# A change to a kernel

A Trainium2 kernel in raw Bass. Each change is traced through the code before it is run; then its result is given, and at the end why.

## The inputs

From the reference program:

~~~python
kernel_name = 'mk_seq_preln_d2_jaxref_r4_36dde3'
~~~

The reference program's inputs, by name, type and shape:

~~~text
L0_attn_x: float32 [4, 1024, 256]
L0_attn_Wq: float32 [256, 1024]
L0_attn_Wk: float32 [256, 1024]
L0_attn_Wv: float32 [256, 1024]
L0_attn_Wbeta: float32 [256, 16]
L0_attn_b_beta: float32 [16]
L0_attn_Wout: float32 [1024, 256]
L0_ffn_Wr: float32 [256, 8]
L0_ffn_W1: float32 [8, 256, 1024]
L0_ffn_W2: float32 [8, 1024, 256]
L1_attn_q_w: float32 [16, 64, 256]
L1_attn_q_b: float32 [16, 1, 64]
L1_attn_k_w: float32 [16, 64, 256]
L1_attn_k_b: float32 [16, 1, 64]
L1_attn_v_w: float32 [16, 64, 256]
L1_attn_v_b: float32 [16, 1, 64]
L1_attn_l_w: float32 [256, 1024]
L1_attn_l_b: float32 [1, 256]
L1_ffn_gate_w: float32 [256, 8]
L1_ffn_gate_b: float32 [8]
L1_ffn_w1: float32 [8, 256, 1024]
L1_ffn_b1: float32 [8, 1024]
L1_ffn_w2: float32 [8, 1024, 256]
L1_ffn_b2: float32 [8, 256]
~~~

## The kernel

This version passes the check below. Parts that the changes do not touch are left out, as marked.

~~~python
import numpy as np
from contextlib import ExitStack
import concourse.bass as bass
from concourse import mybir
F32 = mybir.dt.float32
BF16 = mybir.dt.bfloat16
I32 = mybir.dt.int32
U32 = mybir.dt.uint32
ALU = mybir.AluOpType
ACT = mybir.ActivationFunctionType
AX = mybir.AxisListType
P = 128
B, S, D = 4, 1024, 256
H, DH = 16, 64
HP = H // 2
KD = D // P
C = 64
NCH = S // C
LEVELS = 6
LN_EPS = 1e-5
NORM_EPS = 1e-12
SQ_EPS = NORM_EPS * NORM_EPS
C_ID = 0
C_ID2 = C_ID + P
C_LVL = C_ID2 + C
C_CAUSAL = C_LVL + LEVELS * C
C_TRI = C_CAUSAL + C
C_ONE = C_TRI + P
C_EXP = C_ONE + P
C_RANK = C_EXP + 8
C_ALL = C_RANK + 8
def shape_constants():
    c = np.zeros((P, C_ALL), np.float32)
    row = np.arange(P)[:, None]
    c[:, C_ID:C_ID + P] = row == np.arange(P)[None]
    s, t = row % C, np.arange(C)[None]
    c[:, C_ID2:C_ID2 + C] = s == t
    for l in range(LEVELS):
        same = (s >> (l + 1)) == (t >> (l + 1))
        c[:, C_LVL + l * C:C_LVL + (l + 1) * C] = same & ((t >> l) % 2 == 1) & ((s >> l) % 2 == 0)
    c[:, C_CAUSAL:C_CAUSAL + C] = -1.0 * (s <= t)
    c[:, C_TRI:C_TRI + P] = row <= np.arange(P)[None]
    c[:, C_ONE:C_ONE + P] = 1.0
    c[:, C_EXP:C_EXP + 8] = np.arange(8)[None]
    c[:, C_RANK:C_RANK + 8] = 8 - np.arange(8)[None]
    return c
# ... lines 47 to 52 stand in the diff
    def __call__(self, *values):
        for reg, value in zip(self.regs, values):
            self.eng.reg_mov(reg, value)
        return self.regs[:len(values)]
def delta_layer(nc, consts, x, Wq, Wk, Wv, Wbeta, b_beta, Wout, x1):
    held = []
    with ExitStack() as ctx:
        def sb(name, shape, dt=F32):
            return ctx.enter_context(nc.sbuf_tensor("dl_" + name, shape, dt))
        def sem(name):
# ... lines 63 to 68 stand in the diff
        wbeta = sb("wbeta", [P, KD, H])
        bbeta = sb("bbeta", [P, HP])
        x_ln = sb("x_ln", [P, 2, D])
        x_res = sb("x_res", [P, 2, D])
        y = sb("y", [P, 2, D])
        bn = sb("bn", [P, 2, 6])
        mv = sb("mv", [P, 2, 2])
        std = sb("std", [P, 2])
# ... lines 77 to 83 stand in the diff
        beta = sb("beta", [P, B, HP])
        sq = sb("sq", [P, 2, HP, DH])
        ss = sb("ss", [P, B, HP])
        ssc = sb("ssc", [P, B, HP])
        kn = sb("kn", [P, B, HP])
        rkn = sb("rkn", [P, B, HP])
        K = sb("K", [P, B, HP, DH])
        V = sb("V", [P, B, HP, DH])
        QT = sb("QT", [P, HP, B, C])
        KT = sb("KT", [P, B, HP, C])
        PT = sb("PT", [P, B, HP, C])
        G = sb("G", [P, 2, HP, C])
        BT = sb("BT", [P, 2, LEVELS, HP, C])
        T = sb("T", [P, 2, HP, C])
        TT = sb("TT", [P, B, HP, C])
        X = sb("X", [P, 2, HP, C])
        N = sb("N", [P, B, HP, DH])
        R = sb("R", [P, B, HP, DH])
# ... lines 102 to 108 stand in the diff
        k_ps, sq_ok, ss_ok, ssc_ok, kn_ok, rkn_ok, k_ok = map(
            sem, ("k_ps", "sq_ok", "ss_ok", "ssc_ok", "kn_ok", "rkn_ok", "k_ok"))
        v_ps, v_ok, q_ps, q_ok, kt_ps, kt_ok = map(sem, ("v_ps", "v_ok", "q_ps", "q_ok", "kt_ps", "kt_ok"))
        g_ps, g_ok, p_ps, p_ok, bt_ok = map(sem, ("g_ps", "g_ok", "p_ps", "p_ok", "bt_ok"))
        x_ps, xx_ok, tx_ps, t_ok, xt2_ps, tt_ok = map(sem, ("x_ps", "xx_ok", "tx_ps", "t_ok", "xt2_ps", "tt_ok"))
# ... lines 114 to 131 stand in the diff
            for h in range(2):
                sp.dma_start(bbeta[C * h:C * h + C, :], b_beta.rearrange("(a h) -> h a", h=2)[h:h + 1, :]
                             .broadcast_to([C, HP]), allow_slow_non_contiguous=True).then_inc(weights, 16)
# ... lines 135 to 282 stand in the diff
            def pairs(out, lhsT, rhs):
                for a in range(HP):
                    for h in range(2):
# ... lines 286 to 410 stand in the diff
NT = B * S // P
GT = 4
def expert_layer(nc, name, consts, x, Wr, br, W1, b1, W2, b2, cap, keeps_dropped, out, slots, answers):
    nrow = cap // P if cap % P == 0 else 2
    rp = cap // nrow
    nhalf = 2 if cap > 512 else 1
    half = cap // nhalf
    FT = F // P
    biased = b1 is not None
    last_slot = E_N * cap - 1
    held = []
    with ExitStack() as ctx:
        def sb(n, shape, dt=F32):
            return ctx.enter_context(nc.sbuf_tensor(f"{name}_{n}", shape, dt))
        def sem(n):
            held.append(nc.alloc_semaphore(name=f"{name}_{n}"))
            return held[-1]
        bank = [ctx.enter_context(nc.psum_tensor(f"{name}_bank{i}", [P, 512], F32)) for i in range(8)]
        cst = sb("cst", [P, C_ALL])
        wr = sb("wr", [P, KD, E_N])
        bias_r = sb("bias_r", [P, E_N])
        x_all = sb("x_all", [P, NT, D])
        xn_all = sb("xn_all", [P, NT, D])
        xn = sb("xn", [P, GT, D])
        bn = sb("bn", [P, GT, 6])
        mv = sb("mv", [P, GT, 2])
        eps = sb("eps", [P, 1])
        std = sb("std", [P, GT])
        rstd = sb("rstd", [P, GT])
        xT = sb("xT", [P, GT, KD, P])
# ... lines 441 to 448 left out
        zero = sb("zero", [P, 4 * D])
        w1 = sb("w1", [P, 2, KD, F])
        w2 = sb("w2", [P, 2, FT, D])
        rows = sb("rows", [rp, 2, nrow, D])
        rowsT = sb("rowsT", [P, KD, cap])
# ... lines 454 to 459 left out
        const_in, x_in, zeroed, zero_ok, eps_ok = map(sem, ("const_in", "x_in", "zeroed", "zero_ok", "eps_ok"))
        w_in = [sem("w_in0"), sem("w_in1")]
        stats, moments, std_ok, rstd_ok, xn_ok, xn_kept, xT_ps, xT_ok, lg_ps, lg_ok = map(
            sem, ("stats", "moments", "std_ok", "rstd_ok", "xn_ok", "xn_kept", "xT_ps", "xT_ok", "lg_ps", "lg_ok"))
        chain, ex_ok, once_ok, count_ps, slot_ok = map(sem, ("chain", "ex_ok", "once_ok", "count_ps", "slot_ok"))
        sent = sem("sent")
        rows_in, rT_ps, rT_ok, h_ps, h_act, h_dve, a_ps, a_ok, a_out = map(
            sem, ("rows_in", "rT_ps", "rT_ok", "h_ps", "h_act", "h_dve", "a_ps", "a_ok", "a_out"))
        mixed, out_ok, stored = map(sem, ("mixed", "out_ok", "stored"))
        fetched = [sem(f"fetched{g}") for g in range(NT // GT)]
        ident = cst[:, C_ID:C_ID + P]
# ... lines 471 to 482 left out
        def _(sp):
            sp.dma_start(cst[:], consts).then_inc(const_in, 16)
            sp.dma_start(wr[:], Wr.rearrange("(k p) n -> p k n", p=P)).then_inc(const_in, 16)
            if biased:
                sp.dma_start(bias_r[:], br.unsqueeze(0).broadcast_to([P, E_N])).then_inc(const_in, 16)
                sp.dma_start(b2_sb[:], b2.unsqueeze(0)).then_inc(const_in, 16)
                sp.dma_start(b1_sb[:], b1.rearrange("e (f p) -> p e f", p=P),
                             allow_slow_non_contiguous=True).then_inc(const_in, 16)
            with sp.Fori(0, NT // GT) as g:
                sp.wait_ge(x_in, g * 16)
# ... lines 493 to 726 left out
TB = S // P
def attention_layer(nc, consts, x, WqT, WkT, WvT, bq, bk, bv, WoT, bo, out):
    QH = S // 512
    UNITS = 2 * TB
    held = []
    with ExitStack() as ctx:
        def sb(n, shape, dt=F32):
            return ctx.enter_context(nc.sbuf_tensor(f"at_{n}", shape, dt))
        def sem(n):
            held.append(nc.alloc_semaphore(name=f"at_{n}"))
            return held[-1]
        score = [ctx.enter_context(nc.psum_tensor(f"at_score{i}", [P, S], F32)) for i in range(2)]
        mix = ctx.enter_context(nc.psum_tensor("at_mix", [P, S], F32))
        bank = [ctx.enter_context(nc.psum_tensor(f"at_bank{i}", [P, 512], F32)) for i in range(2)]
        cst = sb("cst", [P, C_ONE + P])
# ... lines 742 to 747 left out
        xn = sb("xn", [P, TB, D])
        bn = sb("bn", [P, TB, 6])
        mv = sb("mv", [P, TB, 2])
        eps = sb("eps", [P, 1])
        std = sb("std", [P, TB])
        rstd = sb("rstd", [P, TB])
        xT = sb("xT", [P, KD, S])
        Q = sb("Q", [P, 2, S])
        K = sb("K", [P, S])
        V = sb("V", [P, TB, P])
# ... lines 758 to 762 left out
        const_in, zero_ok, x_in = map(sem, ("const_in", "zero_ok", "x_in"))
        y_out = sem("y_out")
        w_in = [sem("w_in0"), sem("w_in1")]
        stats, moments, std_ok, rstd_ok, xn_ok, xT_ps, xT_ok = map(
            sem, ("stats", "moments", "std_ok", "rstd_ok", "xn_ok", "xT_ps", "xT_ok"))
        q_ps, q_ok, k_ps, k_ok, v_ps, v_ok = map(sem, ("q_ps", "q_ok", "k_ps", "k_ok", "v_ps", "v_ok"))
        s_ps, top_ok, ntop_ok, e_ok, rsum_ok, vs_ok, c_ps, ct_ok = map(
            sem, ("s_ps", "top_ok", "ntop_ok", "e_ok", "rsum_ok", "vs_ok", "c_ps", "ct_ok"))
        o_ps, y_ok = sem("o_ps"), sem("y_ok")
        ident = cst[:, C_ID:C_ID + P]
# ... lines 773 to 975 left out
    x1, x2, x3 = (scratch(n, [B, S, D]) for n in ("x1", "x2", "x3"))
# ... lines 977 to 1007 left out
~~~

## The check

Each version is built for the chip and then run in the instruction-level simulator with its race detector on. The run must end, and the outputs must be finite and agree with the reference within bounds. A version can fail by a data race, a semaphore race, a deadlock, NaN or inf, wrong values, a read of memory that it has not written, or a refusal by the build. The simulator fills memory that was never written with NaN and refuses most reads of bytes that still belong to an earlier tile. The race detector takes semaphore waits and drains, with what follows from them, as order. Queue order serves between TensorE's matmuls and transposes, except in the row-tile case below; on another engine it does not order a compute instruction's write after an earlier compute instruction's read, whatever the distance. It also counts as data races, when nothing orders them, two engines on one PSUM bank and 32-partition quadrant, reads included; two matmuls from different row tiles of one tiling mode into one bank and quadrant; and two Pool instructions in which different Q7 cores both read or both write the same 16 partitions, the cores being counted from each operand's start partition. A wait on an engine's compute instruction covers its earlier compute instructions. Most reads of SBUF or PSUM bytes last written under another tensor's name are refused, padding included.

## Change 1, to the kernel above

~~~diff
--- before.py
+++ after.py
@@ -47,6 +47,11 @@
 def clear(nc, held):
     nc.clear_and_free_semaphores(held)
     nc.all_engine_barrier()
+START = 1
+def start_counts(nc, held):
+    for s in held:
+        nc.sync.sem_inc(s, START)
+    nc.all_engine_barrier()
 class Counts:
     def __init__(self, eng, name, n=3):
         self.eng, self.regs = eng, [eng.alloc_register(f"{name}_count{i}") for i in range(n)]
@@ -63,6 +68,10 @@
             held.append(nc.alloc_semaphore(name="dl_" + name))
             return held[-1]
         bank = [ctx.enter_context(nc.psum_tensor(f"dl_bank{i}", [P, 512], F32)) for i in range(8)]
+        BG, BP, BX, BTX, BXT = (0, 1), (2, 3), (0, 1), (2, 3), (4, 5)
+        BXN, BBETA = 6, (2, 7)
+        BK, BV, BQ, BKT = ((0, 1), (6, 7)), ((3, 4), (6, 7)), ((5, 2), (6, 7)), ((0, 1), (6, 7))
+        BR, BU, BO, BN, BY = (6, 7), (6, 7), 6, 7, 6
         cst = sb("cst", [P, C_TRI])
         wq, wk, wv = (sb(n, [P, KD, H * DH]) for n in ("wq", "wk", "wv"))
         wout = sb("wout", [P, HP, D])
@@ -77,7 +86,7 @@
         eps = sb("eps", [P, 1])
         rstd = sb("rstd", [P, 2])
         xn = sb("xn", [P, 2, D])
-        xc = sb("xc", [P, KD, B * C])
+        xc = sb("xc", [P, 2, KD, P])
         z = sb("z", [P, B, HP])
         ez = sb("ez", [P, B, HP])
         ez1 = sb("ez1", [P, B, HP])
@@ -102,7 +111,7 @@
         U = sb("U", [P, B, HP, DH])
         OT = sb("OT", [P, HP, B, C])
         weights, state0 = sem("weights"), sem("state0")
-        x_in, r_in, stored = sem("x_in"), sem("r_in"), sem("stored")
+        x_in, r_in, stored = ([sem(f"{n}{u}") for u in range(2)] for n in ("x_in", "r_in", "stored"))
         stats, moments, std_ok, rstd_ok, xn_ok, xt_ps, xc_ok = map(
             sem, ("stats", "moments", "std_ok", "rstd_ok", "xn_ok", "xt_ps", "xc_ok"))
         beta_ps, z_ok, ez_ok, ez1_ok, beta_ok = map(sem, ("beta_ps", "z_ok", "ez_ok", "ez1_ok", "beta_ok"))
@@ -114,18 +123,38 @@
         r_ps, r_ok, u_ps, u_ok, o_ps, o_ok, n_ps, n_ok = map(
             sem, ("r_ps", "r_ok", "u_ps", "u_ok", "o_ps", "o_ok", "n_ps", "n_ok"))
         y_ps, y_ok = sem("y_ps"), sem("y_ok")
+        start_counts(nc, held)
         ident = cst[:, C_ID:C_ID + P]
         ident2 = cst[:, C_ID2:C_ID2 + C]
         N_WEIGHTS = 8
+        ALL_WEIGHTS = 16 * N_WEIGHTS + START
+        def x_count(f, l, j):
+            return f * (2 * LEVELS) + (2 * l + j + 1)
+        def t_count(f, l, j):
+            return f * (2 * (LEVELS - 1)) + (2 * l + j + 1)
+        def tx_count(f, l, j):
+            return f * (2 * (LEVELS - 2)) + (2 * (l - 1) + j + 1)
+        def xx_count(f, l, j):
+            return f * (2 * (LEVELS - 1)) + (2 * (l - 1) + j + 1)
         def over_pairs(m):
             return m.unsqueeze(1).broadcast_to([P, HP, C])
         def over_cols(v):
             return v.unsqueeze(2).broadcast_to([P, HP, C])
         def grid(b):
             return bank[b][:].rearrange("p (a c) -> p a c", a=HP)
+        def steps(eng, front, body):
+            front(0, 0)
+            with eng.Fori(0, NCH - 1) as c:
+                body(c, False)
+            body(NCH - 1, True)
         block = ctx.enter_context(nc.Block())
         @block.sync
         def _(sp):
+            def load(dst, c, u, done):
+                for h in range(2):
+                    sp.dma_start(dst[C * h:C * h + C, u], x[2 * u + h, bass.ts(c, C), :]).then_inc(done[u], 16)
+            load(x_ln, 0, 0, x_in)
+            load(x_ln, 0, 1, x_in)
             sp.dma_start(cst[:], consts[:, 0:C_TRI]).then_inc(weights, 16)
             sp.dma_start(wk[:], Wk.rearrange("(k p) n -> p k n", p=P)).then_inc(weights, 16)
             sp.dma_start(wbeta[:], Wbeta.rearrange("(k p) n -> p k n", p=P)).then_inc(weights, 16)
@@ -135,148 +164,276 @@
             sp.dma_start(wv[:], Wv.rearrange("(k p) n -> p k n", p=P)).then_inc(weights, 16)
             sp.dma_start(wq[:], Wq.rearrange("(k p) n -> p k n", p=P)).then_inc(weights, 16)
             sp.dma_start(wout[:], Wout.rearrange("(a p) n -> p a n", p=P)).then_inc(weights, 16)
-            with sp.Fori(0, NCH) as c:
-                sp.wait_ge(xn_ok, c * 2)
-                for h in range(2):
-                    sp.dma_start(x_ln[C * h:C * h + C],
-                                 x[h::2, bass.ts(c, C), :].rearrange("b t d -> t b d")).then_inc(x_in, 16)
-                sp.wait_ge(y_ok, c)
-                for h in range(2):
-                    sp.dma_start(x_res[C * h:C * h + C],
-                                 x[h::2, bass.ts(c, C), :].rearrange("b t d -> t b d")).then_inc(r_in, 16)
+            def body(c, last):
+                for u in range(2):
+                    sp.wait_ge(y_ok, c * 2 + (max(u - 1, 0) + START))
+                    load(x_res, c, u, r_in)
+                for u in range(0 if last else 2):
+                    sp.wait_ge(xn_ok, c * 2 + (u + 1 + START))
+                    load(x_ln, c + 1, u, x_in)
+                for u in range(2):
+                    sp.wait_ge(y_ok, c * 2 + (u + 1 + START))
+                    for h in range(2):
+                        sp.dma_start(x1[2 * u + h, bass.ts(c, C), :], y[C * h:C * h + C, u]).then_inc(stored[u], 16)
+            with sp.Fori(0, NCH - 1) as c:
+                body(c, False)
+            body(NCH - 1, True)
+            for u in range(2):
+                sp.wait_ge(stored[u], NCH * 32 + START)
         @block.gpsimd
         def _(pool):
-            pool.wait_ge(weights, 16 * N_WEIGHTS)
-            with pool.Fori(0, NCH) as c:
-                for b in range(B):
-                    j = b % 2
-                    pool.wait_ge(g_ok, c * 4 + b + 1)
-                    pool.wait_ge(x_ps, (c * 4 + max(b - 2, 0)) * LEVELS + (LEVELS if b >= 2 else 0))
-                    for l in range(LEVELS):
-                        m = cst[:, C_LVL + l * C:C_LVL + (l + 1) * C]
+            pool.wait_ge(weights, ALL_WEIGHTS)
+            with pool.Fori(0, 2 * NCH) as f:
+                pool.wait_ge(x_ps, f * (2 * LEVELS) + START)
+                for l in range(LEVELS):
+                    m = cst[:, C_LVL + l * C:C_LVL + (l + 1) * C]
+                    for j in range(2):
+                        if l == 0:
+                            pool.wait_ge(g_ok, f * 2 + (j + 1 + START))
                         pool.tensor_tensor(BT[:, j, l], G[:, j], over_pairs(m), ALU.mult).then_inc(bt_ok, 1)
-                pool.wait_ge(y_ok, c + 1)
-                for h in range(2):
-                    pool.dma_start(x1[h::2, bass.ts(c, C), :].rearrange("b t d -> t b d"),
-                                   y[C * h:C * h + C]).then_inc(stored, 16)
-            pool.wait_ge(stored, NCH * 32)
         @block.scalar
         def _(act):
-            counts = Counts(act, "dl")
-            with act.Fori(0, NCH) as c:
-                act.wait_ge(moments, c * 2 + 2)
-                act.activation(std[:], mv[:, :, 1], ACT.Sqrt, bias=eps[:, 0:1]).then_inc(std_ok, 1)
-                act.wait_ge(xt_ps, c + 1)
-                act.activation(xc[:].rearrange("p k t -> p (k t)"), bank[1][:], ACT.Copy).then_inc(xc_ok, 1)
-                act.wait_ge(z_ok, c + 1)
-                act.activation(ez[:], z[:], ACT.Exp, scale=-1.0).then_inc(ez_ok, 1)
-                for b in range(B):
-                    act.wait_ge(k_ps, c * 4 + b + 1)
-                    if b >= 2:
-                        act.wait_ge(ss_ok, c * 4 + b - 1)
-                    act.activation(sq[:, b % 2], grid(b), ACT.Square).then_inc(sq_ok, 1)
-                act.wait_ge(ssc_ok, c + 1)
-                act.activation(kn[:], ssc[:], ACT.Sqrt).then_inc(kn_ok, 1)
-                for b in range(B):
-                    act.wait_ge(v_ps, c * 4 + b + 1)
-                    act.activation(V[:, b], grid(4 + b), ACT.Copy).then_inc(v_ok, 1)
-                for q in range(4):
-                    act.wait_ge(q_ps, c * 4 + q + 1)
-                    act.activation(QT[:, 2 * q:2 * q + 2].rearrange("p a b t -> p (a b t)"), bank[4 + q][:],
-                                   ACT.Copy, scale=-1.0).then_inc(q_ok, 1)
-                for b in range(B):
-                    act.wait_ge(kt_ps, c * 4 + b + 1)
-                    act.activation(KT[:, b], grid(b), ACT.Copy).then_inc(kt_ok, 1)
-                for lanes in ((0, 1), (2, 3)):
-                    for l in range(1, LEVELS):
-                        for b in lanes:
-                            act.wait_ge(x_ps, (c * 4 + lanes[0]) * LEVELS + 2 * l + b % 2 + 1)
-                            act.activation(X[:, b % 2], grid(b % 2), ACT.Copy).then_inc(xx_ok, 1)
-                for b in range(B):
-                    act.wait_ge(o_ps, c * 4 + b + 1)
-                    act.activation(OT[:, :, b], grid(b), ACT.Copy).then_inc(o_ok, 1)
+            def ln_std(c, u):
+                act.wait_ge(moments, c * 2 + (u + 1 + START))
+                act.activation(std[:, u:u + 1], mv[:, u, 1:2], ACT.Sqrt, bias=eps[:, 0:1]).then_inc(std_ok, 1)
+            def keep_xc(c, u):
+                act.wait_ge(xt_ps, c * 2 + (u + 1 + START))
+                act.activation(xc[:, u].rearrange("p k t -> p (k t)"), bank[BXN][:, 0:KD * P], ACT.Copy
+                               ).then_inc(xc_ok, 1)
+            def exp_z(c, u):
+                act.wait_ge(z_ok, c * 2 + (u + 1 + START))
+                act.activation(ez[:, 2 * u:2 * u + 2], z[:, 2 * u:2 * u + 2], ACT.Exp, scale=-1.0).then_inc(ez_ok, 1)
+            def square_k(c, u, j):
+                b = 2 * u + j
+                act.wait_ge(k_ps, c * 4 + (b + 1 + START))
+                act.wait_ge(ss_ok, c * 4 + (2 * u + START))
+                act.activation(sq[:, j], grid(BK[u][j]), ACT.Square).then_inc(sq_ok, 1)
+            def sqrt_k(c, u):
+                act.wait_ge(ssc_ok, c * 2 + (u + 1 + START))
+                act.activation(kn[:, 2 * u:2 * u + 2], ssc[:, 2 * u:2 * u + 2], ACT.Sqrt).then_inc(kn_ok, 1)
+            def keep_v(c, u, j):
+                act.wait_ge(v_ps, c * 4 + (2 * u + j + 1 + START))
+                act.activation(V[:, 2 * u + j], grid(BV[u][j]), ACT.Copy).then_inc(v_ok, 1)
+            def keep_q(c, u, q):
+                act.wait_ge(q_ps, c * 4 + (2 * u + q + 1 + START))
+                act.activation(QT[:, 4 * q:4 * q + 4, 2 * u:2 * u + 2].rearrange("p a b t -> p a (b t)"),
+                               bank[BQ[u][q]][:].rearrange("p (a t) -> p a t", a=4), ACT.Copy, scale=-1.0
+                               ).then_inc(q_ok, 1)
+            def keep_kt(c, u, j):
+                act.wait_ge(kt_ps, c * 4 + (2 * u + j + 1 + START))
+                act.activation(KT[:, 2 * u + j], grid(BKT[u][j]), ACT.Copy).then_inc(kt_ok, 1)
+            def keep_o(c, u, j):
+                act.wait_ge(o_ps, c * 4 + (2 * u + j + 1 + START))
+                act.activation(OT[:, :, 2 * u + j], grid(BO), ACT.Copy).then_inc(o_ok, 1)
+            def inverse(c, u, slot):
+                f = c * 2 + u
+                slot(0)
+                for l in range(LEVELS):
+                    for j in range(2 if l else 0):
+                        act.wait_ge(x_ps, x_count(f, l, j) + START)
+                        act.activation(X[:, j], grid(BX[j]), ACT.Copy).then_inc(xx_ok, 1)
+                    slot(2 * l + 1)
+                    slot(2 * l + 2)
+            def front(c, u, s=None):
+                if s in (None, 0):
+                    ln_std(c, u)
+                if s in (None, 2):
+                    keep_xc(c, u)
+                if s in (None, 3):
+                    square_k(c, u, 0)
+                if s in (None, 4):
+                    square_k(c, u, 1)
+                    exp_z(c, u)
+                if s in (None, 5):
+                    sqrt_k(c, u)
+                if s in (None, 6):
+                    keep_v(c, u, 0)
+                if s in (None, 7):
+                    keep_v(c, u, 1)
+                if s in (None, 8):
+                    keep_q(c, u, 0)
+                if s in (None, 9):
+                    keep_q(c, u, 1)
+                if s in (None, 10):
+                    keep_kt(c, u, 0)
+                if s in (None, 11):
+                    keep_kt(c, u, 1)
+            def body(c, last):
+                inverse(c, 0, lambda s: front(c, 1, s))
+                def with_state(s):
+                    if s == 3:
+                        keep_o(c, 0, 0)
+                    if s == 4:
+                        keep_o(c, 0, 1)
+                    if not last:
+                        if s == 8:
+                            ln_std(c + 1, 0)
+                        if s == 12:
+                            keep_xc(c + 1, 0)
+                inverse(c, 1, with_state)
+                if not last:
+                    square_k(c + 1, 0, 0)
+                    square_k(c + 1, 0, 1)
+                    exp_z(c + 1, 0)
+                keep_o(c, 1, 0)
+                if not last:
+                    sqrt_k(c + 1, 0)
+                    keep_v(c + 1, 0, 0)
+                    keep_v(c + 1, 0, 1)
+                keep_o(c, 1, 1)
+                if not last:
+                    keep_q(c + 1, 0, 0)
+                    keep_q(c + 1, 0, 1)
+                    keep_kt(c + 1, 0, 0)
+                    keep_kt(c + 1, 0, 1)
+            act.wait_ge(state0, 2 + START)
+            steps(act, front, body)
         @block.vector
         def _(dve):
             counts = Counts(dve, "dl")
+            def ln_stats(c, u):
+                dve.wait_ge(x_in[u], c * 32 + (32 + START))
+                dve.bn_stats(bn[:, u], x_ln[:, u]).then_inc(stats, 1)
+                at = counts(c * 2 + (u + 1 + START))
+                dve.wait_ge(weights, ALL_WEIGHTS)
+                dve.wait_ge(stats, at[0])
+                dve.bn_aggr(mv[:, u], bn[:, u]).then_inc(moments, 1)
+            def ln_apply(c, u):
+                dve.wait_ge(std_ok, c * 2 + (u + 1 + START))
+                dve.reciprocal(rstd[:, u:u + 1], std[:, u:u + 1]).then_inc(rstd_ok, 1)
+                dve.wait_ge(rstd_ok, c * 2 + (u + 1 + START))
+                dve.tensor_scalar(xn[:, u], x_ln[:, u], mv[:, u, 0:1], rstd[:, u:u + 1],
+                                  ALU.subtract, ALU.mult).then_inc(xn_ok, 1)
+            def rates_z(c, u):
+                dve.wait_ge(beta_ps, c * 2 + (u + 1 + START))
+                dve.tensor_tensor(z[:, 2 * u:2 * u + 2],
+                                  bank[BBETA[u]][:, 0:2 * HP].rearrange("p (j a) -> p j a", j=2),
+                                  bbeta[:].unsqueeze(1).broadcast_to([P, 2, HP]), ALU.add).then_inc(z_ok, 1)
+            def rates(c, u):
+                lanes = slice(2 * u, 2 * u + 2)
+                dve.wait_ge(ez_ok, c * 2 + (u + 1 + START))
+                dve.tensor_scalar(ez1[:, lanes], ez[:, lanes], 1.0, None, ALU.add).then_inc(ez1_ok, 1)
+                dve.wait_ge(ez1_ok, c * 2 + (u + 1 + START))
+                dve.reciprocal(beta[:, lanes], ez1[:, lanes]).then_inc(beta_ok, 1)
+            def sum_squares(c, u, j):
+                dve.wait_ge(sq_ok, c * 4 + (2 * u + j + 1 + START))
+                dve.tensor_reduce(ss[:, 2 * u + j], sq[:, j], AX.X, ALU.add).then_inc(ss_ok, 1)
+            def floor_squares(c, u):
+                lanes = slice(2 * u, 2 * u + 2)
+                dve.wait_ge(ss_ok, c * 4 + (2 * u + 2 + START))
+                dve.tensor_scalar(ssc[:, lanes], ss[:, lanes], SQ_EPS, None, ALU.max).then_inc(ssc_ok, 1)
+            def keys(c, u):
+                lanes = slice(2 * u, 2 * u + 2)
+                dve.wait_ge(kn_ok, c * 2 + (u + 1 + START))
+                dve.reciprocal(rkn[:, lanes], kn[:, lanes]).then_inc(rkn_ok, 1)
+                dve.wait_ge(rkn_ok, c * 2 + (u + 1 + START))
+                for j in range(2):
+                    b = 2 * u + j
+                    dve.tensor_tensor(K[:, b], grid(BK[u][j]), over_cols(rkn[:, b]), ALU.mult).then_inc(k_ok, 1)
+            def inverse(c, u, slot):
+                f = c * 2 + u
+                dve.wait_ge(beta_ok, f + (1 + START))
+                for j in range(2):
+                    dve.wait_ge(g_ps, f * 2 + (j + 1 + START))
+                    dve.wait_ge(bt_ok, f * (2 * LEVELS) + START)
+                    dve.tensor_tensor(G[:, j], grid(BG[j]), over_cols(beta[:, 2 * u + j]), ALU.mult).then_inc(g_ok, 1)
+                for j in range(2):
+                    dve.wait_ge(p_ps, f * 2 + (j + 1 + START))
+                    dve.tensor_tensor(PT[:, 2 * u + j], grid(BP[j]), over_pairs(cst[:, C_CAUSAL:C_CAUSAL + C]),
+                                      ALU.mult).then_inc(p_ok, 1)
+                slot(0)
+                for j in range(2):
+                    dve.wait_ge(bt_ok, x_count(f, 0, j) + START)
+                    dve.tensor_tensor(TT[:, 2 * u + j], over_pairs(ident2), BT[:, j, 0], ALU.subtract
+                                      ).then_inc(tt_ok, 1)
+                for j in range(2):
+                    dve.wait_ge(x_ps, x_count(f, 0, j) + START)
+                    dve.tensor_tensor(T[:, j], over_pairs(ident2), grid(BX[j]), ALU.subtract).then_inc(t_ok, 1)
+                slot(1)
+                slot(2)
+                for l in range(1, LEVELS):
+                    slot(2 * l + 1)
+                    for j in range(2):
+                        b = 2 * u + j
+                        if l < LEVELS - 1:
+                            dve.wait_ge(tx_ps, tx_count(f, l, j) + START)
+                            dve.wait_ge(t_ok, t_count(f, l - 1, j) + START)
+                            dve.tensor_tensor(T[:, j], T[:, j], grid(BTX[j]), ALU.subtract).then_inc(t_ok, 1)
+                        dve.wait_ge(xt2_ps, xx_count(f, l, j) + START)
+                        dve.wait_ge(tt_ok, x_count(f, l - 1, j) + START)
+                        dve.tensor_tensor(TT[:, b], TT[:, b], grid(BXT[j]), ALU.subtract).then_inc(tt_ok, 1)
+                    slot(2 * l + 2)
+            def add_v(c, u, j):
+                b = 2 * u + j
+                dve.wait_ge(r_ps, c * 4 + (b + 1 + START))
+                dve.tensor_tensor(R[:, b], grid(BR[j]), V[:, b], ALU.add).then_inc(r_ok, 1)
+            def scale_u(c, u, j):
+                b = 2 * u + j
+                dve.wait_ge(u_ps, c * 4 + (b + 1 + START))
+                dve.tensor_tensor(U[:, b], grid(BU[j]), over_cols(beta[:, b]), ALU.mult).then_inc(u_ok, 1)
+            def new_state(c, u, j):
+                b = 2 * u + j
+                dve.wait_ge(n_ps, c * 4 + (b + 1 + START))
+                dve.tensor_tensor(N[:, b], N[:, b], grid(BN), ALU.subtract).then_inc(n_ok, 1)
+            def residual(c, u):
+                dve.wait_ge(y_ps, c * 2 + (u + 1 + START))
+                dve.wait_ge(r_in[u], c * 32 + (32 + START))
+                dve.wait_ge(stored[u], c * 32 + START)
+                dve.tensor_tensor(y[:, u], bank[BY][:, 0:D], x_res[:, u], ALU.add).then_inc(y_ok, 1)
+            def front(c, u, s=None):
+                if s in (None, 0):
+                    ln_stats(c, u)
+                if s in (None, 1):
+                    ln_apply(c, u)
+                if s in (None, 3):
+                    rates_z(c, u)
+                    sum_squares(c, u, 0)
+                if s in (None, 4):
+                    sum_squares(c, u, 1)
+                    floor_squares(c, u)
+                    rates(c, u)
+                if s in (None, 5):
+                    keys(c, u)
+            def body(c, last):
+                inverse(c, 0, lambda s: front(c, 1, s))
+                def with_state(s):
+                    if s == 0:
+                        add_v(c, 0, 0)
+                        add_v(c, 0, 1)
+                    if s == 1:
+                        scale_u(c, 0, 0)
+                        scale_u(c, 0, 1)
+                    if s == 3:
+                        new_state(c, 0, 0)
+                    if s == 4:
+                        new_state(c, 0, 1)
+                    if s == 6:
+                        residual(c, 0)
+                    if not last:
+                        if s == 8:
+                            ln_stats(c + 1, 0)
+                        if s == 9:
+                            ln_apply(c + 1, 0)
+                inverse(c, 1, with_state)
+                add_v(c, 1, 0)
+                add_v(c, 1, 1)
+                if not last:
+                    rates_z(c + 1, 0)
+                    sum_squares(c + 1, 0, 0)
+                scale_u(c, 1, 0)
+                scale_u(c, 1, 1)
+                if not last:
+                    sum_squares(c + 1, 0, 1)
+                    floor_squares(c + 1, 0)
+                    rates(c + 1, 0)
+                    keys(c + 1, 0)
+                new_state(c, 1, 0)
+                new_state(c, 1, 1)
+                residual(c, 1)
             dve.memset(N[:], 0.0).then_inc(state0, 1)
             dve.memset(eps[:], LN_EPS).then_inc(state0, 1)
-            dve.wait_ge(weights, 16 * N_WEIGHTS)
-            with dve.Fori(0, NCH) as c:
-                dve.wait_ge(x_in, c * 32 + 32)
-                for u in range(2):
-                    dve.bn_stats(bn[:, u], x_ln[:, u]).then_inc(stats, 1)
-                for u in range(2):
-                    at = counts(c * 2 + u + 1)
-                    dve.wait_ge(weights, 16 * N_WEIGHTS)
-                    dve.wait_ge(stats, at[0])
-                    dve.bn_aggr(mv[:, u], bn[:, u]).then_inc(moments, 1)
-                dve.wait_ge(std_ok, c + 1)
-                dve.reciprocal(rstd[:], std[:]).then_inc(rstd_ok, 1)
-                dve.wait_ge(rstd_ok, c + 1)
-                for u in range(2):
-                    dve.tensor_scalar(xn[:, u], x_ln[:, u], mv[:, u, 0:1], rstd[:, u:u + 1],
-                                      ALU.subtract, ALU.mult).then_inc(xn_ok, 1)
-                dve.wait_ge(beta_ps, c + 1)
-                dve.tensor_tensor(z[:], bank[7][:, 0:B * HP].rearrange("p (b a) -> p b a", b=B),
-                                  bbeta[:].unsqueeze(1).broadcast_to([P, B, HP]), ALU.add).then_inc(z_ok, 1)
-                dve.wait_ge(ez_ok, c + 1)
-                dve.tensor_scalar(ez1[:], ez[:], 1.0, None, ALU.add).then_inc(ez1_ok, 1)
-                dve.wait_ge(ez1_ok, c + 1)
-                dve.reciprocal(beta[:], ez1[:]).then_inc(beta_ok, 1)
-                for b in range(B):
-                    dve.wait_ge(sq_ok, c * 4 + b + 1)
-                    dve.tensor_reduce(ss[:, b], sq[:, b % 2], AX.X, ALU.add).then_inc(ss_ok, 1)
-                dve.wait_ge(ss_ok, c * 4 + 4)
-                dve.tensor_scalar(ssc[:], ss[:], SQ_EPS, None, ALU.max).then_inc(ssc_ok, 1)
-                dve.wait_ge(kn_ok, c + 1)
-                dve.reciprocal(rkn[:], kn[:]).then_inc(rkn_ok, 1)
-                dve.wait_ge(rkn_ok, c + 1)
-                for b in range(B):
-                    dve.tensor_tensor(K[:, b], grid(b), over_cols(rkn[:, b]), ALU.mult).then_inc(k_ok, 1)
-                dve.wait_ge(beta_ok, c + 1)
-                for lanes in ((0, 1), (2, 3)):
-                    for b in lanes:
-                        j = b % 2
-                        dve.wait_ge(g_ps, c * 4 + b + 1)
-                        if b >= 2:
-                            dve.wait_ge(bt_ok, (c * 4 + b - 1) * LEVELS)
-                        dve.tensor_tensor(G[:, j], grid(j), over_cols(beta[:, b]), ALU.mult).then_inc(g_ok, 1)
-                    for b in lanes:
-                        j = b % 2
-                        dve.wait_ge(p_ps, c * 4 + b + 1)
-                        dve.tensor_tensor(PT[:, b], grid(6 + j), over_pairs(cst[:, C_CAUSAL:C_CAUSAL + C]),
-                                          ALU.mult).then_inc(p_ok, 1)
-                    for b in lanes:
-                        j = b % 2
-                        dve.wait_ge(bt_ok, (c * 4 + b) * LEVELS + 1)
-                        dve.tensor_tensor(TT[:, b], over_pairs(ident2), BT[:, j, 0], ALU.subtract).then_inc(tt_ok, 1)
-                        dve.wait_ge(x_ps, (c * 4 + lanes[0]) * LEVELS + j + 1)
-                        dve.tensor_tensor(T[:, j], over_pairs(ident2), grid(j), ALU.subtract).then_inc(t_ok, 1)
-                    for l in range(1, LEVELS):
-                        for b in lanes:
-                            j = b % 2
-                            n = (c * 4 + lanes[0]) * LEVELS + 2 * l + j
-                            if l < LEVELS - 1:
-                                dve.wait_ge(tx_ps, (c * 4 + lanes[0]) * (LEVELS - 2) + 2 * (l - 1) + j + 1)
-                                dve.wait_ge(t_ok, (c * 4 + lanes[0]) * (LEVELS - 1) + 2 * l + j - 1)
-                                dve.tensor_tensor(T[:, j], T[:, j], grid(2 + j), ALU.subtract).then_inc(t_ok, 1)
-                            dve.wait_ge(xt2_ps, (c * 4 + lanes[0]) * (LEVELS - 1) + 2 * (l - 1) + j + 1)
-                            dve.wait_ge(tt_ok, n - 1)
-                            dve.tensor_tensor(TT[:, b], TT[:, b], grid(4 + j), ALU.subtract).then_inc(tt_ok, 1)
-                for b in range(B):
-                    dve.wait_ge(r_ps, c * 4 + b + 1)
-                    dve.tensor_tensor(R[:, b], grid(b), V[:, b], ALU.add).then_inc(r_ok, 1)
-                for b in range(B):
-                    dve.wait_ge(u_ps, c * 4 + b + 1)
-                    dve.tensor_tensor(U[:, b], grid(4 + b), over_cols(beta[:, b]), ALU.mult).then_inc(u_ok, 1)
-                for b in range(B):
-                    dve.wait_ge(n_ps, c * 4 + b + 1)
-                    dve.tensor_tensor(N[:, b], N[:, b], grid(4 + b), ALU.subtract).then_inc(n_ok, 1)
-                dve.wait_ge(y_ps, c + 1)
-                dve.wait_ge(r_in, c * 32 + 32)
-                dve.wait_ge(stored, c * 32)
-                dve.tensor_tensor(y[:].rearrange("p u d -> p (u d)"), bank[0][:],
-                                  x_res[:].rearrange("p u d -> p (u d)"), ALU.add).then_inc(y_ok, 1)
+            dve.wait_ge(weights, ALL_WEIGHTS)
+            steps(dve, front, body)
         @block.tensor
         def _(pe):
             counts = Counts(pe, "dl")
@@ -286,125 +443,203 @@
                         rows = slice(C * h, C * h + C)
                         last = pe.matmul(out[rows, a], lhsT(rows, a), rhs(rows, a), start=True, stop=True)
                 return last
-            def natural(out, w, b):
+            def natural(out, w, u, j):
                 wh = w[:].rearrange("p k (a h d) -> p k h a d", h=2, d=DH)
                 for k in range(KD):
                     for h in range(2):
-                        last = pe.matmul(out[C * h:C * h + C], xc[:, k, C * b:C * b + C], wh[:, k, h],
+                        last = pe.matmul(out[C * h:C * h + C], xc[:, u, k, C * j:C * j + C], wh[:, k, h],
                                          start=(k == 0), stop=(k == KD - 1))
                 return last
-            pe.wait_ge(weights, 16 * N_WEIGHTS)
-            pe.wait_ge(state0, 2)
-            with pe.Fori(0, NCH) as c:
-                for u in range(2):
-                    pe.wait_ge(xn_ok, c * 2 + u + 1)
-                    for k in range(KD):
-                        last = pe.transpose(bank[1][:, k * 256 + u * P:k * 256 + u * P + P],
-                                            xn[:, u, k * P:k * P + P], ident)
+            def turn_x(c, u):
+                at = counts(c * 2 + (u + 1 + START), c * 2 + (u + START))
+                pe.wait_ge(weights, ALL_WEIGHTS)
+                pe.wait_ge(xn_ok, at[0])
+                if u == 1:
+                    pe.wait_ge(kt_ok, c * 4 + (2 + START))
+                pe.wait_ge(y_ok, at[1])
+                for k in range(KD):
+                    last = pe.transpose(bank[BXN][:, k * P:(k + 1) * P], xn[:, u, k * P:(k + 1) * P], ident)
                 last.then_inc(xt_ps, 1)
-                pe.wait_ge(xc_ok, c + 1)
-                pe.wait_ge(n_ok, c * 4)
-                pe.wait_ge(y_ok, c)
+            def rates(c, u):
+                pe.wait_ge(xc_ok, c * 2 + (u + 1 + START))
                 wbh = wbeta[:].rearrange("p k (a h) -> p k h a", h=2)
-                for b in range(B):
+                for j in range(2):
                     for h in range(2):
                         for k in range(KD):
-                            last = pe.matmul(bank[7][C * h:C * h + C, b * HP:(b + 1) * HP],
-                                             xc[:, k, C * b:C * b + C], wbh[:, k, h],
+                            last = pe.matmul(bank[BBETA[u]][C * h:C * h + C, j * HP:(j + 1) * HP],
+                                             xc[:, u, k, C * j:C * j + C], wbh[:, k, h],
                                              start=(k == 0), stop=(k == KD - 1))
                 last.then_inc(beta_ps, 1)
-                for b in range(B):
-                    natural(grid(b), wk, b).then_inc(k_ps, 1)
-                for b in range(B):
-                    if b == 3:
-                        pe.wait_ge(z_ok, c + 1)
-                    natural(grid(4 + b), wv, b).then_inc(v_ps, 1)
-                for q in range(4):
-                    pe.wait_ge(v_ok, c * 4 + q + 1)
-                    for a in (0, 1):
-                        for k in range(KD):
-                            m = (2 * q + a) * P
-                            last = pe.matmul(bank[4 + q][:, a * 256:a * 256 + 256], wq[:, k, m:m + P], xc[:, k],
-                                             start=(k == 0), stop=(k == KD - 1))
-                    last.then_inc(q_ps, 1)
-                for b in range(B):
-                    at = counts(c * 4 + b + 1)
-                    pe.wait_ge(weights, 16 * N_WEIGHTS)
-                    pe.wait_ge(k_ok, at[0])
-                    pairs(grid(b), lambda r, a: K[r, b, a], lambda r, a: ident2[r]).then_inc(kt_ps, 1)
-                for lanes in ((0, 1), (2, 3)):
-                    for b in lanes:
-                        j = b % 2
-                        at = counts(c * 4 + max(b, 1) + 1)
-                        pe.wait_ge(weights, 16 * N_WEIGHTS)
-                        pe.wait_ge(kt_ok, at[0])
-                        pairs(grid(j), lambda r, a: KT[r, b, a], lambda r, a: KT[r, b, a]).then_inc(g_ps, 1)
-                    for b in lanes:
-                        j = b % 2
-                        at = counts(c * 4 + 4, c * 4 + max(b - 1, 0))
-                        pe.wait_ge(weights, 16 * N_WEIGHTS)
-                        pe.wait_ge(q_ok, at[0])
-                        pe.wait_ge(p_ok, at[1])
-                        pairs(grid(6 + j), lambda r, a: KT[r, b, a], lambda r, a: QT[r, a, b]).then_inc(p_ps, 1)
-                    for l in range(LEVELS):
-                        for b in lanes:
-                            j = b % 2
-                            if l == 0:
-                                at = counts((c * 4 + b) * LEVELS + 1, c * 4 + b + 1)
-                                pe.wait_ge(weights, 16 * N_WEIGHTS)
-                                pe.wait_ge(bt_ok, at[0])
-                                pe.wait_ge(g_ok, at[1])
-                            else:
-                                first = c * 4 + lanes[0]
-                                at = counts((c * 4 + b) * LEVELS + l + 1, first * (LEVELS - 1) + 2 * (l - 1) + j + 1,
-                                            first * (LEVELS - 1) + max(2 * (l - 2) + j + 1, 0))
-                                pe.wait_ge(weights, 16 * N_WEIGHTS)
-                                pe.wait_ge(bt_ok, at[0])
-                                pe.wait_ge(t_ok, at[1])
+            def keys(c, u, j):
+                pe.wait_ge(xc_ok, c * 2 + (u + 1 + START))
+                if j == 1:
+                    pe.wait_ge(z_ok, c * 2 + (u + 1 + START))
+                natural(grid(BK[u][j]), wk, u, j).then_inc(k_ps, 1)
+            def values(c, u, j):
+                pe.wait_ge(k_ok, c * 4 + (2 * u + j + 1 + START))
+                natural(grid(BV[u][j]), wv, u, j).then_inc(v_ps, 1)
+            def queries(c, u, q):
+                pe.wait_ge(v_ok, c * 4 + (2 * u + q + 1 + START))
+                for a in range(4):
+                    for k in range(KD):
+                        m = (4 * q + a) * P
+                        last = pe.matmul(bank[BQ[u][q]][:, a * P:(a + 1) * P], wq[:, k, m:m + P], xc[:, u, k],
+                                         start=(k == 0), stop=(k == KD - 1))
+                last.then_inc(q_ps, 1)
+            def turn_keys(c, u, j):
+                b = 2 * u + j
+                at = counts(c * 4 + (b + 1 + START), c * 4 + (b + 1 + START))
+                pe.wait_ge(weights, ALL_WEIGHTS)
+                pe.wait_ge(k_ok, at[0])
+                pe.wait_ge(q_ok, at[1])
+                pairs(grid(BKT[u][j]), lambda r, a: K[r, b, a], lambda r, a: ident2[r]).then_inc(kt_ps, 1)
+            def inverse(c, u, slot):
+                f = c * 2 + u
+                for j in range(2):
+                    b = 2 * u + j
+                    at = counts(c * 4 + (2 * u + 2 + START))
+                    pe.wait_ge(weights, ALL_WEIGHTS)
+                    pe.wait_ge(kt_ok, at[0])
+                    pairs(grid(BG[j]), lambda r, a: KT[r, b, a], lambda r, a: KT[r, b, a]).then_inc(g_ps, 1)
+                for j in range(2):
+                    b = 2 * u + j
+                    at = counts(c * 4 + (2 * u + 2 + START), c * 4 + (2 * u + 2 + START))
+                    pe.wait_ge(weights, ALL_WEIGHTS)
+                    pe.wait_ge(q_ok, at[0])
+                    pe.wait_ge(v_ok, at[1])
+                    pairs(grid(BP[j]), lambda r, a: KT[r, b, a], lambda r, a: QT[r, a, b]).then_inc(p_ps, 1)
+                slot(0)
+                for l in range(LEVELS):
+                    for j in range(2):
+                        if l == 0:
+                            at = counts(x_count(f, 0, j) + START, f * 2 + (j + 1 + START))
+                            pe.wait_ge(weights, ALL_WEIGHTS)
+                            pe.wait_ge(bt_ok, at[0])
+                            pe.wait_ge(g_ok, at[1])
+                            src = lambda r, a: ident2[r]
+                        else:
+                            at = counts(x_count(f, l, j) + START, t_count(f, l - 1, j) + START,
+                                        (xx_count(f, l - 1, j) if l > 1 else f) + START)
+                            pe.wait_ge(weights, ALL_WEIGHTS)
+                            pe.wait_ge(bt_ok, at[0])
+                            pe.wait_ge(t_ok, at[1])
+                            if l > 1:
                                 pe.wait_ge(xx_ok, at[2])
-                            src = (lambda r, a: T[r, j, a]) if l else (lambda r, a: ident2[r])
-                            pairs(grid(j), lambda r, a: BT[r, j, l, a], src).then_inc(x_ps, 1)
-                        if l == 0:
-                            continue
-                        for b in lanes:
-                            j = b % 2
-                            at = counts((c * 4 + lanes[0]) * (LEVELS - 1) + 2 * (l - 1) + j + 1,
-                                        (c * 4 + lanes[0]) * LEVELS + 2 * (l - 1) + j + 1)
-                            pe.wait_ge(weights, 16 * N_WEIGHTS)
-                            pe.wait_ge(xx_ok, at[0])
-                            pe.wait_ge(tt_ok, at[1])
-                            if l < LEVELS - 1:
-                                pairs(grid(2 + j), lambda r, a: TT[r, b, a], lambda r, a: X[r, j, a]).then_inc(tx_ps, 1)
-                            pairs(grid(4 + j), lambda r, a: X[r, j, a], lambda r, a: TT[r, b, a]).then_inc(xt2_ps, 1)
-                at = counts(c * 4 * LEVELS + 4 * LEVELS, c * 4 + 4)
-                pe.wait_ge(weights, 16 * N_WEIGHTS)
-                pe.wait_ge(tt_ok, at[0])
-                pe.wait_ge(p_ok, at[1])
-                for b in range(B):
-                    pairs(grid(b), lambda r, a: KT[r, b, a], lambda r, a: N[r, b, a]).then_inc(r_ps, 1)
-                for b in range(B):
-                    at = counts(c * 4 + b + 1)
-                    pe.wait_ge(weights, 16 * N_WEIGHTS)
-                    pe.wait_ge(r_ok, at[0])
-                    pairs(grid(4 + b), lambda r, a: TT[r, b, a], lambda r, a: R[r, b, a]).then_inc(u_ps, 1)
-                for b in range(B):
-                    at = counts(c * 4 + b + 1)
-                    pe.wait_ge(weights, 16 * N_WEIGHTS)
-                    pe.wait_ge(u_ok, at[0])
-                    for a in range(HP):
-                        for h in range(2):
-                            r = slice(C * h, C * h + C)
-                            pe.matmul(grid(b)[r, a], N[r, b, a], QT[r, a, b], start=True, stop=False)
-                            last = pe.matmul(grid(b)[r, a], U[r, b, a], PT[r, b, a], start=False, stop=True)
-                    last.then_inc(o_ps, 1)
-                    pairs(grid(4 + b), lambda r, a: K[r, b, a], lambda r, a: U[r, b, a]).then_inc(n_ps, 1)
-                pe.wait_ge(o_ok, c * 4 + 4)
-                for u in range(2):
-                    for a in range(HP):
-                        last = pe.matmul(bank[0][:, u * D:(u + 1) * D],
-                                         OT[:, a, 2 * u:2 * u + 2].rearrange("p b t -> p (b t)"), wout[:, a],
-                                         start=(a == 0), stop=(a == HP - 1))
+                            src = lambda r, a: T[r, j, a]
+                        pairs(grid(BX[j]), lambda r, a: BT[r, j, l, a], src).then_inc(x_ps, 1)
+                    slot(2 * l + 1)
+                    for j in range(2 if l else 0):
+                        b = 2 * u + j
+                        at = counts(xx_count(f, l, j) + START, x_count(f, l - 1, j) + START,
+                                    f * 2 + (j + 1 + START))
+                        pe.wait_ge(weights, ALL_WEIGHTS)
+                        pe.wait_ge(xx_ok, at[0])
+                        pe.wait_ge(tt_ok, at[1])
+                        if l == 1:
+                            pe.wait_ge(p_ok, at[2])
+                        if l < LEVELS - 1:
+                            pairs(grid(BTX[j]), lambda r, a: TT[r, b, a], lambda r, a: X[r, j, a]).then_inc(tx_ps, 1)
+                        pairs(grid(BXT[j]), lambda r, a: X[r, j, a], lambda r, a: TT[r, b, a]).then_inc(xt2_ps, 1)
+                    slot(2 * l + 2)
+            def recall(c, u, j):
+                b = 2 * u + j
+                at = counts(c * 4 + (b + START), c * 2 + (u + START), c * 4 + (4 if u == 0 else 2) + START)
+                pe.wait_ge(weights, ALL_WEIGHTS)
+                pe.wait_ge(n_ok, at[0])
+                pe.wait_ge(y_ok, at[1])
+                if u == 0:
+                    pe.wait_ge(kt_ok, at[2])
+                pairs(grid(BR[j]), lambda r, a: KT[r, b, a], lambda r, a: N[r, b, a]).then_inc(r_ps, 1)
+            def solve(c, u, j):
+                b = 2 * u + j
+                at = counts(c * 4 + (b + 1 + START), x_count(c * 2 + u, LEVELS - 1, j) + START)
+                pe.wait_ge(weights, ALL_WEIGHTS)
+                pe.wait_ge(r_ok, at[0])
+                pe.wait_ge(tt_ok, at[1])
+                pairs(grid(BU[j]), lambda r, a: TT[r, b, a], lambda r, a: R[r, b, a]).then_inc(u_ps, 1)
+            def answer(c, u, j):
+                b = 2 * u + j
+                at = counts(c * 4 + (2 * u + 2 + START), c * 4 + (b + START), c * 4 + (2 * u + 2 + START))
+                pe.wait_ge(weights, ALL_WEIGHTS)
+                pe.wait_ge(u_ok, at[0])
+                pe.wait_ge(o_ok, at[1])
+                for a in range(HP):
+                    for h in range(2):
+                        r = slice(C * h, C * h + C)
+                        pe.matmul(grid(BO)[r, a], N[r, b, a], QT[r, a, b], start=True, stop=False)
+                        last = pe.matmul(grid(BO)[r, a], U[r, b, a], PT[r, b, a], start=False, stop=True)
+                last.then_inc(o_ps, 1)
+                at = counts(c * 4 + (b + START))
+                pe.wait_ge(weights, ALL_WEIGHTS)
+                pe.wait_ge(n_ok, at[0])
+                pairs(grid(BN), lambda r, a: K[r, b, a], lambda r, a: U[r, b, a]).then_inc(n_ps, 1)
+            def project(c, u):
+                pe.wait_ge(o_ok, c * 4 + (2 * u + 2 + START))
+                for a in range(HP):
+                    last = pe.matmul(bank[BY][:, 0:D], OT[:, a, 2 * u:2 * u + 2].rearrange("p b t -> p (b t)"),
+                                     wout[:, a], start=(a == 0), stop=(a == HP - 1))
                 last.then_inc(y_ps, 1)
+            def front(c, u, s=None):
+                if s in (None, 2):
+                    turn_x(c, u)
+                if s in (None, 3):
+                    rates(c, u)
+                    keys(c, u, 0)
+                if s in (None, 4):
+                    keys(c, u, 1)
+                if s in (None, 6):
+                    values(c, u, 0)
+                if s in (None, 7):
+                    values(c, u, 1)
+                if s in (None, 8):
+                    queries(c, u, 0)
+                if s in (None, 9):
+                    queries(c, u, 1)
+                if s in (None, 10):
+                    turn_keys(c, u, 0)
+                if s in (None, 11):
+                    turn_keys(c, u, 1)
+            def body(c, last):
+                inverse(c, 0, lambda s: front(c, 1, s))
+                def with_state(s):
+                    if s == 0:
+                        recall(c, 0, 0)
+                        recall(c, 0, 1)
+                    if s == 1:
+                        solve(c, 0, 0)
+                        solve(c, 0, 1)
+                    if s == 3:
+                        answer(c, 0, 0)
+                    if s == 4:
+                        answer(c, 0, 1)
+                    if s == 6:
+                        project(c, 0)
+                    if s == 12 and not last:
+                        turn_x(c + 1, 0)
+                inverse(c, 1, with_state)
+                recall(c, 1, 0)
+                recall(c, 1, 1)
+                if not last:
+                    rates(c + 1, 0)
+                    keys(c + 1, 0, 0)
+                solve(c, 1, 0)
+                solve(c, 1, 1)
+                if not last:
+                    keys(c + 1, 0, 1)
+                answer(c, 1, 0)
+                if not last:
+                    values(c + 1, 0, 0)
+                    values(c + 1, 0, 1)
+                answer(c, 1, 1)
+                if not last:
+                    queries(c + 1, 0, 0)
+                    queries(c + 1, 0, 1)
+                    turn_keys(c + 1, 0, 0)
+                    turn_keys(c + 1, 0, 1)
+                project(c, 1)
+            pe.wait_ge(weights, ALL_WEIGHTS)
+            pe.wait_ge(state0, 2 + START)
+            steps(pe, front, body)
     clear(nc, held)
 E_N = 8
 F = 1024
~~~

### Trace

1. Hunks in order.
- `START = 1` and `start_counts`: `nc.sync.sem_inc(s, START)` on every held semaphore, then an all-engine barrier.
- Bank names: inverse work in banks 0 to 5; `BXN`, `BR`, `BU`, `BO`, `BN`, `BY` in 6 and 7; the front's banks depend on `u`.
- `xc` becomes `[P, 2, KD, P]`, the same bytes as `[P, KD, 256]`.
- `x_in`, `r_in`, `stored` become pairs, one per `u`.
- Count helpers and `steps`: `front(0, 0)`, then a loop over NCH-1 = 15 bodies, then `body(15, True)`.
- SP: loads, residual loads and stores per `u`; the stores move here from Pool.
- Pool: loops over f = 2c+u and writes `BT`.
- ACT, DVE, PE: each pipelined so that `front(c, 1)` runs inside `inverse(c, 0)`, the state work of (c,0) inside `inverse(c, 1)`, and `front(c+1, 0)` around the tail.

2. Is the start offset ordered? `sem_inc` comes from the sync engine and the barrier follows, before `nc.Block()`. Each held semaphore holds 1 before any engine's code begins. The DMA page says a DMA semaphore "must be 0 at first DMA use; wait for multiples of 16". Here `weights` starts at 1 and is waited for at 16*8+1 = 129. The eight DMAs (cst, wk, wbeta, two bbeta, wv, wq, wout) give exactly 129, so the arithmetic agrees. Whether the builder objects to the offset is not shown.

3. SP loads, first trip. `load(x_ln, 0, u, x_in)` makes two DMAs of [64, 256] per `u`, so `x_in[u]` reaches 33, and DVE waits for `c * 32 + (32 + START)` = 33. The reload waits for `xn_ok >= c*2 + u + 2`: at c=0, u=0 that is 2, reached after `xn(0,0)`. That count also covers `bn_stats`, since a wait on an engine's compute instruction covers its earlier compute instructions. The `x_res` loads wait for `y_ok >= 2c+1`, which is 1 at c=0 and holds from the start. Both close.

4. Shapes. `xn[:, u]` has partitions (h, t) with b = 2u+h; its transpose puts (h t) on columns, and `natural` takes `xc[:, u, k, C*j:...]`, which is lane 2u+j. `queries` writes four 128-column pieces per bank, 512 fp32 in all, exactly one bank. `QT[:, 4q:4q+4, 2u:2u+2]` has adjacent b and t, so the merge is legal.

5. Banks in `front(0, 0)`. Could queries in bank 2 overwrite beta before DVE reads it? `keys(0,0,1)` waits for `z_ok >= 2`, the completion of `rates_z(0,0)`, before any query is issued. Could `turn_keys` overwrite bank 0 while K is being read? It waits for `k_ok`, and K follows `kn_ok`, which follows the squares on ACT. The order is covered.

6. Banks in `inverse(0, 0)` up to slot 2. G goes into 0 and 1 after `kt_ok >= 3`, when both KT copies are done. P goes into 2 and 3 after `q_ok >= 3` and `v_ok >= 3`. X at level 0 waits for `bt_ok` and `g_ok`, the latter meaning that the G bank has been read. Pool's level-0 products wait for `g_ok >= j+2`. DVE's `TT` waits for `bt_ok >= x_count(0,0,j)+1` = 2 and 3, and Pool increments in the order (l, j), so these counts match.

7. PE `turn_x`, the guard on bank 6. The lines are `at = counts(c * 2 + (u + 1 + START), c * 2 + (u + START))` and `pe.wait_ge(y_ok, at[1])`. `y_ok` is incremented only in `residual`, once per (c, u), from a start value of 1.
- (0,0): threshold 0+0+1 = 1. It holds at once.
- (0,1): threshold 0+1+1 = 2. It needs one residual, namely `residual(0, 0)`.

Does that residual come earlier? `turn_x(0, 1)` is `front(c, 1, s)` at s=2, called from `inverse(0, 0)` on PE after level 0. `residual(0, 0)` is in DVE's `with_state` at s=6, which belongs to `inverse(0, 1)`, the later call.

8. Could DVE reach `residual(0, 0)` while PE is held? It begins with `dve.wait_ge(y_ps, c * 2 + (u + 1 + START))` = 2. `y_ps` is incremented only by `project`, and `project(0, 0)` is in PE's `inverse(0, 1)` at s=6, behind the held `turn_x(0, 1)` on the same queue. DVE also stops sooner: at slot 3 `rates_z(0, 1)` waits for `beta_ps >= 3`, which PE's `rates(0, 1)` would supply after `turn_x(0, 1)`. So PE waits for DVE and DVE waits for PE.

9. Could another increment meet the threshold? SP, ACT and Pool never increment `y_ok`; only SP and PE wait on it. `start_counts` adds exactly 1. Nothing raises it to 2.

10. Is the same mismatch present later? `turn_x(c+1, 0)` at s=12 of `inverse(c, 1)` waits for `y_ok >= 2(c+1)+1` = 2c+3, which needs `residual(c, 1)`. That residual follows `project(c, 1)` at the tail of body c, after `turn_x` on PE. It would block too, in all 15 loop bodies, were the first block absent. The bank-6 reader that matters for `turn_x(c + 1, 0)` is `residual(c, 0)`, which leaves `y_ok` at 2c+2, and for `turn_x(c, 1)` it is `residual(c - 1, 1)`, which leaves it at 2c+1, so the threshold is one too high in both places.

11. What do the other engines do at the stop? SP has met `xn_ok >= 2` and `xn_ok >= 3`, because DVE's `ln_apply(0, 1)` at slot 1 needs only ACT's `ln_std(0, 1)`. SP then waits for `y_ok >= 2`. ACT waits for `xt_ps >= 3` in `keep_xc(0, 1)`. Pool can finish its six levels of f=0, then waits for `x_ps >= 13`, while only the two level-0 products have arrived. All five engines are held.

12. Is a race met before the stop? In `ln_stats(0, 1)` the `bn[:, 1]` and `mv[:, 1]` slices are apart from those of u=0, and `stats` is waited for at 3. `std[:, 1:2]` and `xn[:, 1]` are also untouched by (0,0). `bank[BXN]` is not rewritten, since PE stops first. DVE's `T` reads of banks 0 and 1 follow `x_ps`, and PE does not rewrite them before its stop. ACT waits for `state0 >= 3` before using `eps`. Nothing unordered appears in this prefix.

13. Weighing. The circular wait at `turn_x(0, 1)` is independent of timing and lies in the first body. The start value of 1 on DMA semaphores is a small chance of a build refusal. Forecast: the run stops with PE waiting for `y_ok >= 2`, a count that only work behind it on the same queue can lead to; a deadlock.

Verdict before the run: it deadlocks (chance of passing: 2 in 100).

### Result

The version deadlocked.

~~~text
DeadlockException: Deadlock detected!
simulate(): machine quiescent with 11 timeline(s) still parked — deadlock:
  Core 0: DVE waits for PE, PE waits for DVE.
  The program has branches, so an instruction said to be still to come may never run.
  Core 0: DVE is stuck at I-624 (TensorTensor, kernel.py:309): dl_beta_ps (Sem115) is 2 and must be >= 3. PE I-1511 (Matmult, kernel.py:469) would add 1, but comes 45 instructions after I-1445, where PE is stuck; 2 more instructions would add to it.
  Core 0: PE is stuck at I-1445 (Matmult, kernel.py:461): dl_y_ok (Sem153) is 1 and must be >= 2. DVE I-860 (TensorTensor, kernel.py:382) would add 1, but comes 101 instructions after I-624, where DVE is stuck; 3 more instructions would add to it.
  Core 0: SP is stuck at I-193 (DMACopy, kernel.py:177): dl_y_ok (Sem153) is 1 and must be >= 2. DVE I-860 (TensorTensor, kernel.py:382) would add 1, but comes 101 instructions after I-624, where DVE is stuck; 3 more instructions would add to it.
  Core 0: ACT is stuck at I-290 (Activation, kernel.py:201): dl_xt_ps (Sem113) is 2 and must be >= 3. PE I-1446 (Matmult, kernel.py:461) would add 1, but co
~~~

## Trying a fix

Steps 7 to 10 found it: PE I-1445, `dl_y_ok` 1 against 2; DVE I-624, `dl_beta_ps` 2 against 3. `recall` also asks for its own later `n_ok`: lower to lane-pair start. Bank 6, refilled by `turn_x(c + 1, 0)`, needs `xc_ok` before `recall(c, 1, 0)`.

~~~diff
--- before.py
+++ after.py
@@ -452,5 +452,5 @@
                 return last
             def turn_x(c, u):
-                at = counts(c * 2 + (u + 1 + START), c * 2 + (u + START))
+                at = counts(c * 2 + (u + 1 + START), c * 2 + (u - 1 + START))
                 pe.wait_ge(weights, ALL_WEIGHTS)
                 pe.wait_ge(xn_ok, at[0])
@@ -544,5 +544,5 @@
             def recall(c, u, j):
                 b = 2 * u + j
-                at = counts(c * 4 + (b + START), c * 2 + (u + START), c * 4 + (4 if u == 0 else 2) + START)
+                at = counts(c * 4 + (2 * u + START), c * 2 + (u + START), c * 4 + (4 if u == 0 else 2) + START)
                 pe.wait_ge(weights, ALL_WEIGHTS)
                 pe.wait_ge(n_ok, at[0])
@@ -617,4 +617,5 @@
                     if s == 12 and not last:
                         turn_x(c + 1, 0)
+                        pe.wait_ge(xc_ok, c * 2 + (3 + START))
                 inverse(c, 1, with_state)
                 recall(c, 1, 0)
~~~

`turn_x(c, 1)` now needs `residual(c - 1, 1)`, and `turn_x(c + 1, 0)` needs `residual(c, 0)`; both precede it. Both recalls of a pair need only the preceding state updates, which also free bank 7. The new `xc_ok` wait is met by ACT's slot 12 copy and is absent from the last body. The first threshold becomes 0, already held. A remaining bank hazard or a build limit is the main risk, but the other orders close on reading. Chance of passing: 84 in 100.

The patched version passed the check.

The pass confirms that the three hunks together end the deadlock; no hunk ran alone, and the patched version was not run on a chip. It cures the fault and keeps the pipeline, but PE holds `recall(c, 1, 0)` until ACT's bank 6 copy ends. "its own later `n_ok`" is false: `recall(0, 0, 1)` asked for `new_state(0, 0, 0)`. "which also free bank 7" fails for u=0, where `kt_ok` covers `keep_kt(c, 1, 1)`.

## Why change 1 failed

A wait must count only increments that its own engine's later work does not feed. `turn_x(0, 1)` asked `y_ok` for 2, which only `residual(0, 0)` gives, and that residual needs `project(0, 0)`, issued after `turn_x(0, 1)` on PE. Before the change each engine issued a whole body before its next one, and `pe.wait_ge(y_ok, c)` and `pe.wait_ge(n_ok, c * 4)` asked only for increments of earlier bodies.

A second cycle, not run alone, stood behind the first. `new_state(0, 0, 0)` follows `answer(0, 0, 0)`, which PE issues after `recall(0, 0, 1)`. The repair's `c * 4 + (2 * u + START)` gives 1.

By the code a race came next: `recall(c, 1, 0)` rewrites bank 6 with no order after `keep_xc(c + 1, 0)` reads it. PE and ACT share no queue, so the `xc_ok` wait is needed.

These rules come from the code, the check's description and the message. A chip would hang too: the Trainium skill's page on debugging hangs lists unsatisfiable semaphore waits as a cause.

The trace in hindsight. The forecast was right, by the real cause. Steps 7 and 8 decided it, and they hold. Step 11's stops for SP and ACT also match the printed part.

Two omissions concern `recall`. Its `n_ok` count would block next, at (0, 0, 1) with 2 against 1, and at (0, 1, 1) with 4 against 3. Its write to bank 6 at (c, 1, 0) also lacked order after ACT's `keep_xc(c + 1, 0)`. Step 10's second place, `turn_x(c + 1, 0)`, is mended in the patched version. Its claim that this place would block in all 15 loop bodies, were the first block absent, is false: PE would stop earlier, at `recall(0, 0, 1)`, and would not reach `turn_x(1, 0)`.

Step 2's doubt is settled as to the builder: the program was built and ran with semaphores starting at 1. The rule of 0 at first DMA use, which that step quotes, was not tested on a chip.

To carry over. When a loop is software-pipelined and a bank is shared between stages, recount each reuse wait for the first call of every stage, and check that the increments it needs do not depend on work issued after it on the waiting engine's own queue. Check also that the count covers the bank's last reader. Do this for every wait that the new order affects, those with a per-lane count included, since one cycle can hide the next.
